# A change to a kernel

A Trainium2 kernel in raw Bass. Each change is traced through the code before it is run; then its result is given, and at the end why.

## The inputs

From the reference program:

~~~python
kernel_name = 'mk_metaformer_d2_conv_nhwc768_r2_f59fe3'
~~~

The reference program's inputs, by name, type and shape:

~~~text
x: float32 [1, 32, 32, 384]
L0_conv_qkv_w: float32 [1152, 384]
L0_conv_qkv_b: float32 [1152]
L0_conv_proj_w: float32 [384, 384]
L0_conv_proj_b: float32 [384]
L0_ffn_gate_w: float32 [8, 384]
L0_ffn_gate_b: float32 [8]
L0_ffn_w_fc: float32 [8, 1536, 384]
L0_ffn_b_fc: float32 [8, 1536]
L0_ffn_w_proj: float32 [8, 384, 1536]
L0_ffn_b_proj: float32 [8, 384]
L1_conv_wq: float32 [384, 384]
L1_conv_bq: float32 [384]
L1_conv_wk: float32 [384, 384]
L1_conv_bk: float32 [384]
L1_conv_wv: float32 [384, 384]
L1_conv_bv: float32 [384]
L1_conv_wo: float32 [384, 384]
L1_conv_bo: float32 [384]
L1_conv_attn_biases: float32 [12, 2]
L1_conv_ln1_g: float32 [384]
L1_conv_ln1_b: float32 [384]
L1_conv_ln3_g: float32 [384]
L1_conv_ln3_b: float32 [384]
L1_conv_w1: float32 [384, 1536]
L1_conv_b1: float32 [1536]
L1_conv_w2: float32 [1536, 384]
L1_conv_b2: float32 [384]
L1_ffn_gate_w: float32 [384, 6]
L1_ffn_gate_b: float32 [6]
L1_ffn_w1: float32 [6, 384, 1536]
L1_ffn_b1: float32 [6, 1536]
L1_ffn_w2: float32 [6, 1536, 384]
L1_ffn_b2: float32 [6, 384]
~~~

## The kernel

This version passes the check below. Parts that the changes do not touch are left out, as marked.

~~~python
from contextlib import ExitStack
import numpy as np
import concourse.bass as bass
from concourse import mybir
F32 = mybir.dt.float32
F32R = mybir.dt.float32r
BF16 = mybir.dt.bfloat16
U32 = mybir.dt.uint32
I32 = mybir.dt.int32
ALU = mybir.AluOpType
ACT = mybir.ActivationFunctionType
AX = mybir.AxisListType
P = 128
T = 1024
C = 384
W = C + 1
F = 1536
NT = T // P
NC_ = C // P
NF = F // P
H = 12
D = C // H
HPC = P // D
SCALE = float(D) ** -0.5
HALF = 512
NH = T // HALF
S = 32
V = P // S
ROPE = 8
E0, E1 = 8, 6
EM = 8
TOP = 2
TILES = (TOP * T + (P - 1) * EM) // P
CLEARED = TILES + 2
SLOTS = (TILES + EM + 1) * P
QUARTER = 256
NQ = T // QUARTER
HEADS = (0, 4, 8, 1, 2, 3, 5, 6, 7, 9, 10, 11)
DONE_AT = (5, 8, 11)
ROW_MAX = 96
P_RING = 3
LEAD = 14
NEG = 2
def build(nc, a, out):
    with ExitStack() as ctx:
        program(nc, a, out, ctx)
def maxima_order():
    order = []
    for h in range(H):
        for t in range(NT):
            order.append(("tile", h, t))
            if h and t == NEG - 1:
                order.append(("turn", h - 1, 0))
    order.append(("turn", H - 1, 0))
    return order
def program(nc, a, out, ctx):
    def sb(name, shape, dt=F32, where=ctx):
        return where.enter_context(nc.sbuf_tensor(name, shape, dt))
    def sem(name):
        return ctx.enter_context(nc.semaphore(name))
    grouped = [nc.dram_tensor(f"grouped{n}", (SLOTS, W), F32, kind="Internal").ap() for n in range(2)]
    token_out = nc.dram_tensor("token_out", (TOP * T + P, C), F32, kind="Internal").ap()
    LN_PE = {0: 0, 1: NT, 3: 2 * NT, 4: 3 * NT, 5: 4 * NT}
    XN = {k: NT * k for k in range(6)}
    x_res = sb("x_res", [P, NT, C])
    rows = sb("rows", [P, NT, W])
    flat = rows[:, :, 0:C]
    row_id = rows[:, :, C:W].bitcast(I32)
    xT = sb("xT", [P, NC_, T])
    xn = sb("xn", [P, 2, C])
    ident = sb("ident", [P, P])
    bn_raw = sb("bn_raw", [P, NT, 6])
    bn_mv = sb("bn_mv", [P, NT, 2])
    var_eps = sb("var_eps", [P, NT])
    std = sb("std", [P, NT])
    rstd0 = sb("rstd0", [P, NT])
    newton = sb("newton", [P, NT])
    rstd = sb("rstd", [P, NT])
    affine = sb("affine", [P, 2, 2, NC_])
    tri = sb("tri", [P, P])
    ones = sb("ones", [P, P])
    lanes = sb("lanes", [P, EM])
    limits = sb("limits", [P, EM - 1])
    ids = sb("ids", [P, TOP, NT], I32)
    attT = xT
    with ExitStack() as att:
        q_stack = sb("q_stack", [P, H, T], F32R, att)
        k_stack = sb("k_stack", [P, H, T], F32R, att)
        v_tok = sb("v_tok", [P, NT, C], F32, att)
        w_o = sb("w_o", [P, NC_, C], F32, att)
# ... lines 91 to 95 left out
        key_of = sb("key_of", [P, P], BF16, att)
        bias_of = sb("bias_of", [P, H, P], BF16, att)
        trig = sb("trig", [P, 2, NT, ROPE], F32, att)
        shift = sb("shift", [NT, 2, P], F32R, att)
        with ExitStack() as early:
            w_qkv = sb("w_qkv", [P, NC_, 3 * C], F32, early)
            b_qkv = sb("b_qkv", [P, 3 * C], F32, early)
            stage = sb("stage", [P, 2, 4, NC_, QUARTER], F32R, early)
            qk_tok = sb("qk_tok", [P, 2 * C], F32, early)
            rot = sb("rot", [P, 4, H, ROPE], F32, early)
# ... lines 106 to 123 left out
        before = sb("before", [P, EM, NT], F32, ff)
        count = sb("count", [P, EM], F32, ff)
        filled = sb("filled", [P, EM, EM - 1], F32, ff)
        tiles = sb("tiles", [P, 2, EM], F32, ff)
        tiles_upto = sb("tiles_upto", [P, EM], F32, ff)
        offset = sb("offset", [P, EM], F32, ff)
        place = sb("place", [P, NT, EM], F32, ff)
        picked = sb("picked", [P, TOP, NT, EM], F32, ff)
        slot_f = sb("slot_f", [P, TOP, NT], F32, ff)
        slot = sb("slot", [P, TOP, NT], U32, ff)
        plan = sb("plan", [1, 2, EM], mybir.dt.int32, ff)
        b1 = sb("b1", [P, 15, NF], F32, ff)
        b2 = sb("b2", [8, C], F32, ff)
        w_gate = sb("w_gate", [P, NC_, 8], F32, ff)
        b_gate = sb("b_gate", [P, 8], F32, ff)
        scores = sb("scores", [P, NT, 8], F32, ff)
        top = sb("top", [P, NT, 8], F32, ff)
        top_i = sb("top_i", [P, NT, 8], U32, ff)
        top_f = sb("top_f", [P, NT, 2], F32, ff)
        gates = sb("gates", [P, 4, NT], F32, ff)
        comb = sb("comb", [P, NT, 8], F32, ff)
        comb2 = sb("comb2", [P, NT, 8], F32, ff)
        combT = sb("combT", [8, T], F32, ff)
        ones_row = ones[0:1, :]
    bank = ctx.enter_context(nc.psum_tensor("bank", [P, 8, HALF], F32))
    G = {}
    def named(name):
        if name not in G:
            G[name] = sem(name)
        return G[name]
    loads = {}
    block = ctx.enter_context(nc.Block())
    @block.sync
    def _(sp):
        def load(name, dst, src):
            sp.dma_start(dst, src).then_inc(named(name), 16)
            loads[name] = loads.get(name, 0) + 16
        def attention_weights(n, pre):
            load(f"{pre}w", w_qkv[:, :, :], a[f"{pre}qkv"].rearrange("(c p) n -> p c n", p=P))
            load(f"{pre}w", b_qkv[:, :], a[f"{pre}bqkv"].partition_broadcast(P))
            load(f"{pre}w2", w_o[:, :, :], a[f"{pre}wo"].rearrange("(c p) n -> p c n", p=P))
            load(f"{pre}w2", b_o[:, :], a[f"{pre}bo"].partition_broadcast(P))
        def stacks(n, pre):
            for qr in range(NQ):
                sp.wait_ge(named(f"{pre}lo"), 2 * (qr + 1))
                tok = slice(qr * QUARTER, (qr + 1) * QUARTER)
                for j in range(HPC):
                    done = named(f"{pre}stack{qr % 2}" if j else f"{pre}first{qr % 2}")
                    for stack, rows, kind in ((q_stack, 0, 0), (q_stack, 1, 1), (q_stack, 2, 0),
                                              (k_stack, 0, 2), (k_stack, 1, 2), (k_stack, 2, 3)):
                        sp.dma_start(stack[D * rows:D * rows + D, j:H:HPC, tok].bitcast(F32),
                                     stage[D * j:D * j + D, qr % 2, kind, :, :].bitcast(F32)).then_inc(done, 16)
            for h in range(H):
                sp.wait_ge(named(f"{pre}shift"), h + 1)
                sp.dma_start(q_stack[ROW_MAX:ROW_MAX + 1, HEADS[h], :].rearrange("p (t q) -> p t q", t=NT).bitcast(F32),
                             shift[:, h % 2, :].bitcast(F32)).then_inc(named(f"{pre}shifted{h % 2}"), 16)
        def weights(name, at, w1_src, w2_src):
            sp.dma_start(w1[at][:, :, :], w1_src.rearrange("(c p) n -> p c n", p=P)).then_inc(named(name), 16)
            sp.dma_start(w2[at][:, :, :], w2_src.rearrange("(c p) n -> p c n", p=P)).then_inc(named(name + "2"), 16)
        def later_experts(pre, n_e, flip):
            src1 = a[f"{pre}w1"].rearrange("e k n -> (e k) n")
            src2 = a[f"{pre}w2"].rearrange("e k n -> (e k) n")
            sp.wait_ge(named("plan"), 1 + (pre == "l1"))
            with sp.Fori(1, n_e // 2) as pair:
                for s in range(2):
                    e = pair * 2 + s
                    through = sp.value_load(plan[0:1, 1, bass.ds(e - 1, 1)], min_val=1, max_val=TILES)
                    rows1 = src1[bass.ds(e * C, C), :]
                    rows2 = src2[bass.ds(e * F, F), :]
                    sp.wait_ge(named(f"{pre}y_mm"), through)
                    weights(f"{pre}w{s}_", s ^ flip, rows1, rows2)
        def collect(n, pre):
            sp.wait_ge(named("all_out"), n + 1)
            for q in range(NT // 2):
                for j in range(TOP):
                    r = T * j + 2 * P * q
                    sp.dma_start(y_got[:, j, 2 * q:2 * q + 2, :],
                                 token_out[r:r + 2 * P, :].rearrange("(t p) c -> p t c", p=P)
                                 ).then_inc(named(f"{pre}got{q}"), 16)
        for half in range(2):
            load("x_in", x_res[:, 4 * half:4 * half + 4, :],
                 a["x"][half * HALF:half * HALF + HALF, :].rearrange("(t p) c -> p t c", p=P))
        load("const", affine[:, :, :, :], a["affine"])
        attention_weights(0, "l0")
        stacks(0, "l0")
        sp.wait_ge(named("l0proj_add"), NT)
        load("ffc", b1[:, :, :], a["b1"])
        load("ffc", b2[:, :], a["l0b2"])
        load("ffc", w_gate[:, :, :], a["l0gate_w"].rearrange("(c p) n -> p c n", p=P))
        load("ffc", b_gate[:, :], a["l0gate_b"].partition_broadcast(P))
        for s in range(2):
            weights(f"l0w{s}_", s, a["l0w1"][s], a["l0w2"][s])
        later_experts("l0", E0, 0)
        collect(0, "l0")
        sp.wait_ge(named("l0mix"), NT)
        attention_weights(1, "l1")
        load("l1trig", trig[:, :, :, :], a["trig"])
        load("l1bias", variate[:, 0:2, :], a["attn_biases"].partition_broadcast(P))
        stacks(1, "l1")
        sp.wait_ge(named("l1proj_add"), NT)
        load("ffc", b1[:, :, :], a["b1"])
        load("ffc", b2[0:1, :], a["mlp_b2"])
        weights("mlpw", 0, a["mlp_w1"], a["mlp_w2"])
        weights("l1w0_", 1, a["l1w1"][0], a["l1w2"][0])
        sp.wait_ge(named("ff_add"), NT)
        load("ffc", b2[0:E1, :], a["l1b2"])
        load("ffc", w_gate[:, :, 0:E1], a["l1gate_w"].rearrange("(c p) n -> p c n", p=P))
# ... lines 231 to 234 left out
        for t in range(NT):
            sp.wait_ge(named("l1mix"), t + 1)
            sp.dma_start(out[t * P:(t + 1) * P, :], x_res[:, t, :]).then_inc(named("stored"), 16)
        sp.wait_ge(named("stored"), 16 * NT)
    TABLES = 8
    FFC = [64, 96, 144]
    def variate_tables(pool):
        done = named("vt")
        n = [0]
        def step(ins):
            n[0] += 1
            ins.then_inc(done, 1)
            pool.wait_ge(done, n[0])
        pool.wait_ge(named("l1bias"), 16)
        diff, p1, p2, p3 = (variate[:, i, :] for i in (2, 3, 4, 5))
        r1, r2 = (variate[:, i, :] for i in (6, 7))
        step(pool.tensor_tensor(diff, variate[:, 0, :], variate[:, 1, :], ALU.subtract))
        step(pool.tensor_scalar(diff, diff, float(D) ** 0.5, 0.0, ALU.mult, ALU.add))
        pieces = bias_of[:, 0, 0:3 * H].rearrange("p (i h) -> p i h", i=3)
        step(pool.tensor_copy(pieces[:, 0, :], diff))
        step(pool.tensor_copy(p1, pieces[:, 0, :]))
        step(pool.tensor_tensor(r1, diff, p1, ALU.subtract))
        step(pool.tensor_copy(pieces[:, 1, :], r1))
        step(pool.tensor_copy(p2, pieces[:, 1, :]))
        step(pool.tensor_tensor(r2, r1, p2, ALU.subtract))
        step(pool.tensor_copy(pieces[:, 2, :], r2))
        step(pool.tensor_copy(p3, pieces[:, 2, :]))
        own = variate[:, 8, :]
        for i, piece in ((9, p1), (10, p2), (11, p3)):
            lo = V * (i - 9)
            step(pool.affine_select(out=variate[:, i, :], in_=piece, compare_op=ALU.is_ge, fill=0.0, base=-lo,
                                    pattern=[[0, H]], channel_multiplier=1))
            step(pool.affine_select(out=variate[:, i, :], in_=variate[:, i, :], compare_op=ALU.is_ge, fill=0.0,
                                    base=lo + V - 1, pattern=[[0, H]], channel_multiplier=-1))
        step(pool.tensor_tensor(own, variate[:, 9, :], variate[:, 10, :], ALU.add))
        step(pool.tensor_tensor(own, own, variate[:, 11, :], ALU.add))
        step(pool.memset(key_of[:, :], 0.0))
        for i in range(3):
            for v in range(V):
                step(pool.affine_select(out=key_of[:, S * v:S * v + S], in_=key_of[:, S * v:S * v + S],
                                        compare_op=ALU.not_equal, fill=1.0, base=-(V * i + v),
                                        pattern=[[0, S]], channel_multiplier=1))
        for h in range(H):
            pool.tensor_scalar(bias_of[:, h, :], key_of[:, :], own[:, h:h + 1], None,
                               ALU.mult).then_inc(named("bias_of"), 1)
    def tables(pool):
        done = named("tables")
        pool.memset(tri[:, :], 0.0).then_inc(done, 1)
        pool.wait_ge(done, 1)
        pool.affine_select(out=tri[:, :], in_=tri[:, :], compare_op=ALU.is_ge, fill=1.0, base=0,
                           pattern=[[-1, P]], channel_multiplier=1).then_inc(done, 1)
        pool.memset(ones[:, :], 1.0).then_inc(done, 1)
        pool.iota(lanes[:, :], pattern=[[1, EM]], base=0, channel_multiplier=0,
                  allow_small_or_imprecise_dtypes=True).then_inc(done, 1)
        pool.iota(limits[:, :], pattern=[[P, EM - 1]], base=P, channel_multiplier=0,
                  allow_small_or_imprecise_dtypes=True).then_inc(done, 1)
        pool.iota(ids[:, :, :], pattern=[[T, TOP], [P, NT]], base=0, channel_multiplier=1).then_inc(done, 1)
        pool.memset(rows[:, 0, 0:C], 0.0).then_inc(done, 1)
        pool.iota(row_id[:, 0, :], pattern=[[0, 1]], base=TOP * T, channel_multiplier=1).then_inc(done, 1)
        pool.wait_ge(done, TABLES)
    def clear(pool):
        for n in range(2):
            pool.dma_start(grouped[n][0:CLEARED * P, :].rearrange("(t p) c -> p t c", p=P),
                           rows[:, 0, :].unsqueeze(1).to_broadcast([P, CLEARED, W])).then_inc(named("cleared"), 16)
    def exchange(pool, n, pre, n_e):
        pool.memset(y_tile[:, :], 0.0).then_inc(named("y_zero"), 1)
        pool.iota(id_out[:, :], pattern=[[0, 1]], base=TOP * T, channel_multiplier=1).then_inc(named("y_zero"), 1)
        pool.wait_ge(named("slots"), n + 1)
        for j in range(TOP):
            if j:
                pool.wait_ge(named("second_id"), n + 1)
            for t in range(NT):
                pool.indirect_dma_start(grouped[n][:, :], bass.IndirectOffsetOnAxis(ap=slot[:, j, t:t + 1], axis=0),
                                        rows[:, t, :], None).then_inc(named(f"{pre}sent"), 16)
        pool.wait_ge(named(f"{pre}sent"), 16 * TOP * NT)
        def send_y():
            pool.indirect_dma_start(token_out[:, :], bass.IndirectOffsetOnAxis(ap=id_out[:, 0:1], axis=0),
                                    y_tile[:, :], None).then_inc(named(f"{pre}y_out"), 16)
        loaded, read, y_sb = named(f"{pre}x_in"), named(f"{pre}x_read"), named(f"{pre}y_sb")
        pool.dma_start(x_tile[:, :], grouped[n][0:P, :]).then_inc(loaded, 16)
        pool.wait_ge(named("y_zero"), 2 * n + 2)
        pool.wait_ge(read, 1)
        pool.dma_start(x_tile[:, :], grouped[n][P:2 * P, :]).then_inc(loaded, 16)
        with pool.Fori(0, n_e) as e:
            n_tiles = pool.value_load(plan[0:1, 0, bass.ds(e, 1)], min_val=1, max_val=EM)
            first = pool.value_load(plan[0:1, 1, bass.ds(e, 1)], min_val=0, max_val=TILES - 1)
            with pool.Fori(0, n_tiles) as i:
                g = first + i
                src = grouped[n][bass.ds(g * P + 2 * P, P), :]
                pool.wait_ge(read, g + 2)
                pool.wait_ge(y_sb, g + 1)
                pool.dma_start(x_tile[:, :], src).then_inc(loaded, 16)
                send_y()
        pool.wait_ge(named("last_y"), n + 1)
        send_y()
    @block.gpsimd
    def _(pool):
        pool.memset(ident[:, :], 0.0).then_inc(named("id0"), 1)
        pool.wait_ge(named("id0"), 1)
        pool.affine_select(out=ident[:, :], in_=ident[:, :], compare_op=ALU.not_equal, fill=1.0, base=0,
                           pattern=[[-1, P]], channel_multiplier=1).then_inc(named("ident"), 1)
        pool.wait_ge(named("ident"), 1)
        tables(pool)
        for n, pre in enumerate(("l0", "l1")):
            if n:
                pool.wait_ge(named("l0mix"), NT)
            pool.memset(k_stack[ROW_MAX:ROW_MAX + 1, :, :].bitcast(F32), 1.0).then_inc(named("ones"), 1)
            pool.wait_ge(named("ones"), 2 * n + 1)
            pool.memset(ones_v[:, :], 1.0).then_inc(named("ones"), 1)
            if n:
                variate_tables(pool)
            pool.wait_ge(named("ones"), 2 * n + 2)
            acc = flat if n else x_res
            pool.wait_ge(named(f"{pre}w2"), 32)
            if not n:
                clear(pool)
            pool.wait_ge(named("xn"), NT * (4 if n else 1))
            for t in range(NT):
                pool.tensor_tensor(acc[:, t, :], acc[:, t, :], b_o[:, :], ALU.add).then_inc(named(f"{pre}bo"), 1)
            pool.wait_ge(named(f"{pre}proj_add"), NT)
            exchange(pool, n, pre, E1 if n else E0)
    @block.vector
    def _(dve):
        chain = [0]
        def step(ins):
            chain[0] += 1
            ins.then_inc(named("dve_chain"), 1)
            dve.wait_ge(named("dve_chain"), chain[0])
        def stats(src, t):
            step(dve.bn_stats(bn_raw[:, t, :], src[:, t, :]))
            dve.bn_aggr(bn_mv[:, t, :], bn_raw[:, t, :]).then_inc(named("stats"), 1)
        def normalize(k, src, eps, dst=None):
            dve.wait_ge(named("stats"), NT * (k + 1))
            dve.tensor_scalar(var_eps[:, :], bn_mv[:, :, 1], eps, None, ALU.add).then_inc(named("var"), 1)
            dve.wait_ge(named("std"), k + 1)
            step(dve.reciprocal(rstd0[:, :], std[:, :]))
            step(dve.tensor_tensor(newton[:, :], rstd0[:, :], rstd0[:, :], ALU.mult))
            step(dve.tensor_tensor(newton[:, :], newton[:, :], var_eps[:, :], ALU.mult))
            step(dve.tensor_scalar(newton[:, :], newton[:, :], -0.5, 1.5, ALU.mult, ALU.add))
            step(dve.tensor_tensor(rstd[:, :], newton[:, :], rstd0[:, :], ALU.mult))
            for t in range(NT):
                if k == 1 and t == 0:
                    dve.wait_ge(named("cleared"), 32)
                if dst is None:
                    if t >= 2:
                        dve.wait_ge(named("ln_tr"), LN_PE[k] + t - 1)
                to = dst[:, t, :] if dst is not None else xn[:, t % 2, :]
                dve.tensor_scalar(to, src[:, t, :], bn_mv[:, t, 0:1], rstd[:, t:t + 1],
                                  ALU.subtract, ALU.mult).then_inc(named("xn"), 1)
        def qkv(n, pre):
            dve.wait_ge(named(f"{pre}w"), 32)
            if n:
                dve.wait_ge(named("l1trig"), 16)
            for t in range(NT + 1):
                if t < NT:
                    b = 3 * (t % 2)
                    dve.wait_ge(named(f"{pre}qkv_mm"), t + 1)
                    if t:
                        dve.wait_ge(named(f"{pre}qk_tr"), t)
                    for i in range(2):
                        ins = dve.tensor_tensor(qk_tok[:, C * i:C * i + C], bank[:, b + i, 0:C],
                                                b_qkv[:, C * i:C * i + C], ALU.add)
                    if n:
                        step(ins)
                        ins = rope(t)
                    ins.then_inc(named(f"{pre}qk"), 1)
                    dve.tensor_tensor(v_tok[:, t, :], bank[:, b + 2, 0:C], b_qkv[:, 2 * C:3 * C],
                                      ALU.add).then_inc(named(f"{pre}v"), 1)
                if t:
                    u = t - 1
                    dve.wait_ge(named(f"{pre}hi"), u + 1)
                    if u % 2 == 0 and u >= 4:
                        dve.wait_ge(named(f"{pre}first{u // 2 % 2}"), 16 * 6 * (u // 4))
                        dve.wait_ge(named(f"{pre}stack{u // 2 % 2}"), 16 * 18 * (u // 4))
                    for i in range(2):
                        tok = slice(P * (u % 2), P * (u % 2) + P)
                        ins = dve.tensor_tensor(stage[:, u // 2 % 2, 2 * i + 1, :, tok],
                                                bank[:, 6 + i, 0:C].rearrange("p (c q) -> p c q", c=NC_),
                                                stage[:, u // 2 % 2, 2 * i, :, tok].bitcast(F32), ALU.subtract)
                    ins.then_inc(named(f"{pre}lo"), 1)
        def rope(t):
            cos = trig[:, 0, t, :].unsqueeze(1).to_broadcast([P, H, ROPE])
            sin = trig[:, 1, t, :].unsqueeze(1).to_broadcast([P, H, ROPE])
            for i in range(2):
                qk = qk_tok[:, C * i:C * i + C].rearrange("p (h d) -> p h d", h=H)
                x1, x2 = qk[:, :, 0:ROPE], qk[:, :, D // 2:D // 2 + ROPE]
                dve.tensor_tensor(rot[:, 0], x1, cos, ALU.mult)
                dve.tensor_tensor(rot[:, 1], x2, sin, ALU.mult)
                dve.tensor_tensor(rot[:, 2], x2, cos, ALU.mult)
                step(dve.tensor_tensor(rot[:, 3], x1, sin, ALU.mult))
                dve.tensor_tensor(x1, rot[:, 0], rot[:, 1], ALU.subtract)
                ins = dve.tensor_tensor(x2, rot[:, 2], rot[:, 3], ALU.add)
                if i == 0:
                    step(ins)
            return ins
        def attention(n, pre):
            order = maxima_order()
            at = [0]
            def maxima(count):
                for _ in range(count):
                    if at[0] == len(order):
                        return
                    kind, h, t = order[at[0]]
                    dve.wait_ge(named(f"{pre}mx_mm"), at[0] + 1)
                    pair = 2 * (at[0] % 2)
                    if kind == "tile":
                        ins = dve.tensor_reduce(row_max[:, h, t:t + 1], bank[:, pair:pair + 2, :], AX.XY, ALU.max)
                        ins.then_inc(named(f"{pre}mx_read"), 1)
                        if t == NT - 1:
                            dve.wait_ge(named(f"{pre}mx_read"), NT * (h + 1))
                            dve.tensor_scalar(neg_max[:, h, :], row_max[:, h, :], -1.0, None,
                                              ALU.mult).then_inc(named(f"{pre}neg"), 1)
                    else:
                        if h >= 2:
                            dve.wait_ge(named(f"{pre}shifted{h % 2}"), 16 * (h // 2))
                        dve.tensor_copy(shift[:, h % 2, :], bank[0:NT, pair, 0:P]).then_inc(named(f"{pre}shift"), 1)
                    at[0] += 1
            def divide(c, t):
                tok = slice(t * P, (t + 1) * P)
                step(dve.reciprocal(den[:, c, tok], den[:, c, tok]))
                dve.tensor_tensor(attT[:, c, tok], attT[:, c, tok], den[:, c, tok],
                                  ALU.mult).then_inc(named(f"{pre}att"), 1)
            maxima(LEAD)
# ... lines 458 to 469 left out
        def project(n, pre, acc):
            for t in range(NT):
                dve.wait_ge(named(f"{pre}proj"), t + 1)
                dve.wait_ge(named(f"{pre}bo"), NT)
                dve.tensor_tensor(acc[:, t, :], acc[:, t, :], bank[:, t % 4, 0:C],
                                  ALU.add).then_inc(named(f"{pre}proj_add"), 1)
                dve.wait_ge(named(f"{pre}proj_add"), t + 1)
                if n:
                    step(dve.tensor_tensor(x_res[:, t, :], x_res[:, t, :], acc[:, t, :], ALU.add))
                stats(acc, t)
# ... lines 480 to 524 left out
        def output_bias(k):
# ... lines 526 to 529 left out
            for j, gate in ((0, 3), (1, 2)):
                to = comb if j else comb2
                step(dve.tensor_tensor(to[:, :, :], pick[:, j],
                                       gates[:, gate, :].unsqueeze(2).to_broadcast([P, NT, EM]), ALU.mult))
# ... lines 534 to 544 left out
        def experts(k, pre, n_e):
            y_sb, y_out = named(f"{pre}y_sb"), named(f"{pre}y_out")
            def rows_in():
                return dve.tensor_copy(xT_tile[:, :, :], bank[:, 6, 0:C].rearrange("p (c q) -> p c q", c=NC_))
# ... lines 549 to 554 left out
            with dve.Fori(0, n_e) as e:
                n_tiles = dve.value_load(plan[0:1, 0, bass.ds(e, 1)], min_val=1, max_val=EM)
                first = dve.value_load(plan[0:1, 1, bass.ds(e, 1)], min_val=0, max_val=TILES - 1)
                with dve.Fori(0, n_tiles) as i:
                    g = first + i
                    dve.wait_ge(named(f"{pre}x_tr"), g + 2)
                    rows_in().then_inc(named(f"{pre}xT_sb"), 1)
# ... lines 562 to 577 left out
        def mix(k, pre, last):
            for t in range(NT):
                dve.wait_ge(named(f"{pre}got{t // 2}"), 32)
                step(dve.scalar_tensor_tensor(out=x_res[:, t, :], in0=y_got[:, 0, t, :], scalar=gates[:, 3, t:t + 1],
                                              in1=x_res[:, t, :], op0=ALU.mult, op1=ALU.add))
                dve.scalar_tensor_tensor(out=x_res[:, t, :], in0=y_got[:, 1, t, :], scalar=gates[:, 2, t:t + 1],
                                         in1=x_res[:, t, :], op0=ALU.mult, op1=ALU.add).then_inc(named(f"{pre}mix"), 1)
                dve.wait_ge(named(f"{pre}mix"), t + 1)
                if not last:
                    stats(x_res, t)
        def mlp():
            for t in range(NT):
                dve.wait_ge(named("ff_y"), t + 1)
                dve.tensor_tensor(x_res[:, t, :], x_res[:, t, :], bank[:, 4 + t % 2, 0:C],
                                  ALU.add).then_inc(named("ff_add"), 1)
                dve.wait_ge(named("ff_add"), t + 1)
                stats(x_res, t)
# ... lines 595 to 601 left out
        dve.wait_ge(named("l0proj_add"), NT)
        normalize(1, x_res, 1e-5, flat)
        gating(0, E0, FFC[0])
        routing(0, E0)
        output_bias(0)
        experts(0, "l0", E0)
        mix(0, "l0", False)
        normalize(2, x_res, 1e-6, flat)
        dve.wait_ge(named("xn"), 3 * NT)
        for t in range(NT):
            stats(flat, t)
        normalize(3, flat, 1e-5)
        qkv(1, "l1")
        attention(1, "l1")
        project(1, "l1", flat)
        dve.wait_ge(named("l1proj_add"), NT)
        normalize(4, flat, 1e-5)
        mlp()
        normalize(5, x_res, 1e-5, flat)
        gating(1, E1, FFC[2])
        routing(1, E1)
        output_bias(1)
        experts(1, "l1", E1)
        mix(1, "l1", True)
    @block.scalar
    def _(act):
        def root(k):
            act.wait_ge(named("var"), k + 1)
            act.activation(std[:, :], var_eps[:, :], ACT.Sqrt).then_inc(named("std"), 1)
        def to_xT(k, aff=None):
            if aff is not None:
                act.wait_ge(named("const"), 16)
            for t in range(NT):
                act.wait_ge(named("ln_tr"), LN_PE[k] + t + 1)
                tok = slice(t * P, (t + 1) * P)
                if aff is None:
                    ins = act.activation(xT[:, :, tok], bank[:, t % 4, 0:C].rearrange("p (c q) -> p c q", c=NC_),
                                         ACT.Copy)
                else:
                    for c in range(NC_):
                        ins = act.activation(xT[:, c, tok], bank[:, t % 4, c * P:(c + 1) * P], ACT.Identity,
                                             scale=affine[:, aff, 0, c:c + 1], bias=affine[:, aff, 1, c:c + 1])
                ins.then_inc(named("xT"), 1)
        def high_halves(n, pre):
            for t in range(NT):
                act.wait_ge(named(f"{pre}qk_tr"), t + 1)
                if t % 2 == 0 and t >= 4:
                    act.wait_ge(named(f"{pre}first{t // 2 % 2}"), 16 * 6 * (t // 4))
                    act.wait_ge(named(f"{pre}stack{t // 2 % 2}"), 16 * 18 * (t // 4))
                for i in range(2):
                    ins = act.activation(stage[:, t // 2 % 2, 2 * i, :, P * (t % 2):P * (t % 2) + P],
                                         bank[:, 6 + i, 0:C].rearrange("p (c q) -> p c q", c=NC_), ACT.Copy)
                ins.then_inc(named(f"{pre}hi"), 1)
        def softmax(n, pre):
            def keep(h, i):
                half, sums = divmod(i, 2)
                c, j = divmod(HEADS[h], HPC)
                to = den if sums else attT
                act.activation(to[D * j:D * j + D, c, half * HALF:half * HALF + HALF],
                               bank[D * i:D * i + D, 6 + (h + half) % 2, :],
                               ACT.Copy).then_inc(named(f"{pre}acc_copy"), 1)
            act.wait_ge(named(f"{pre}qkv_mm"), NT)
            for u in range(H * NT):
                h, kt = divmod(u, NT)
                act.wait_ge(named(f"{pre}st"), u + 1)
                if u >= P_RING:
                    act.wait_ge(named(f"{pre}pv"), u - P_RING + 1)
                act.activation(probs[:, u % P_RING, :], bank[:, 4:6, :].rearrange("p a b -> p (a b)"), ACT.Exp,
                               scale=SCALE).then_inc(named(f"{pre}exp"), 1)
                if h and 2 <= kt < 6:
                    act.wait_ge(named(f"{pre}pv"), NT * h)
                    keep(h - 1, kt - 2)
            act.wait_ge(named(f"{pre}pv"), NT * H)
            for i in range(4):
                keep(H - 1, i)
        def mlp_gelu():
            act.wait_ge(named("ffc"), FFC[1])
            for v in range(NH):
                for f in range(NF):
                    act.wait_ge(named("ff_h"), NF * v + f + 1)
                    act.activation(hT[:, v, f, :], bank[:, f % 4, :], ACT.Gelu,
                                   bias=b1[:, E0 + E1, f:f + 1]).then_inc(named("ff_g"), 1)
        def experts(k, pre, n_e, func, row):
            act.wait_ge(named("plan"), k + 1)
            with act.Fori(0, n_e) as e:
                n_tiles = act.value_load(plan[0:1, 0, bass.ds(e, 1)], min_val=1, max_val=EM)
                first = act.value_load(plan[0:1, 1, bass.ds(e, 1)], min_val=0, max_val=TILES - 1)
                with act.Fori(0, n_tiles) as i:
                    for f in range(NF):
                        act.wait_ge(named(f"{pre}h"), (first + i) * NF + (f + 1))
                        act.activation(hT[:, 0, f, 0:P], bank[:, f % 4, 0:P], func,
                                       bias=b1[:, bass.ds(e + row, 1), f]).then_inc(named(f"{pre}g"), 1)
        def gap(k):
            act.wait_ge(named("gap"), k + 1)
            act.activation(gates[:, 1, :], gates[:, 0, :], ACT.Exp).then_inc(named("gap_exp"), 1)
        root(0)
        to_xT(0)
        high_halves(0, "l0")
        softmax(0, "l0")
        root(1)
        to_xT(1)
# ... lines 703 to 710 left out
        to_xT(4, 1)
        mlp_gelu()
        root(5)
        to_xT(5)
        gap(1)
        experts(1, "l1", E1, ACT.Gelu, E0)
    @block.tensor
    def _(pe):
        def transposes(k):
            pe.wait_ge(named("ident"), 1)
            for t in range(NT):
                pe.wait_ge(named("xn"), XN[k] + t + 1)
                if t >= 4:
                    pe.wait_ge(named("xT"), LN_PE[k] + t - 3)
                tile = flat[:, t, :] if k in (1, 5) else xn[:, t % 2, :]
                for c in range(NC_):
                    ins = pe.transpose(bank[:, t % 4, c * P:(c + 1) * P], tile[:, c * P:(c + 1) * P], ident[:, :])
                ins.then_inc(named("ln_tr"), 1)
            pe.wait_ge(named("xT"), LN_PE[k] + NT)
        def qkv(n, pre):
            pe.wait_ge(named(f"{pre}w"), 32)
            for t in range(NT + 1):
                if t < NT:
                    b = 3 * (t % 2)
                    if t >= 2:
                        pe.wait_ge(named(f"{pre}v"), t - 1)
                    for i in range(3):
                        for c in range(NC_):
                            ins = pe.matmul(bank[:, b + i, 0:C], xT[:, c, t * P:(t + 1) * P],
                                            w_qkv[:, c, C * i:C * i + C], start=(c == 0), stop=(c == NC_ - 1))
                    ins.then_inc(named(f"{pre}qkv_mm"), 1)
                if t:
                    u = t - 1
                    pe.wait_ge(named(f"{pre}qk"), u + 1)
                    if u:
                        pe.wait_ge(named(f"{pre}lo"), u)
                    for i in range(2):
                        for c in range(NC_):
                            ins = pe.transpose(bank[:, 6 + i, c * P:(c + 1) * P],
                                               qk_tok[:, C * i + c * P:C * i + c * P + P], ident[:, :])
                    ins.then_inc(named(f"{pre}qk_tr"), 1)
            pe.wait_ge(named(f"{pre}lo"), NT)
            pe.wait_ge(named(f"{pre}v"), NT)
        def attention(n, pre):
            order = maxima_order()
            at = [0]
            for i in range(2):
                pe.wait_ge(named(f"{pre}first{i}"), 16 * 6 * NQ // 2)
            pe.wait_ge(named("ones"), 2 * (n + 1))
            if n:
                pe.wait_ge(named("bias_of"), H)
            def maxima(count):
                for _ in range(count):
                    if at[0] == len(order):
                        return
                    kind, h, t = order[at[0]]
                    if at[0] >= 2:
                        was, h2, t2 = order[at[0] - 2]
                        if was == "tile":
                            pe.wait_ge(named(f"{pre}mx_read"), NT * h2 + t2 + 1)
                        else:
                            pe.wait_ge(named(f"{pre}shift"), h2 + 1)
                    pair = 2 * (at[0] % 2)
                    tok = slice(t * P, (t + 1) * P)
                    head = HEADS[h]
                    if kind == "tile":
                        if h == NC_ and t == 0:
                            for i in range(2):
                                pe.wait_ge(named(f"{pre}stack{i}"), 16 * 18 * NQ // 2)
                        own = t // (HALF // P)
                        for half in range(NH):
                            diag = n and half == own
                            ins = pe.matmul(bank[:, pair + half, :], q_stack[0:ROW_MAX, head, tok],
                                            k_stack[0:ROW_MAX, head, half * HALF:half * HALF + HALF],
                                            start=True, stop=not diag)
                            if diag:
                                o = t * P - own * HALF
                                ins = pe.matmul(bank[:, pair + half, o:o + P], bias_of[:, head, :], key_of[:, :],
                                                start=False, stop=True)
                    else:
                        pe.wait_ge(named(f"{pre}neg"), h + 1)
                        ins = pe.transpose(bank[0:NT, pair, 0:P], neg_max[:, h, :], ident[:, :])
                    ins.then_inc(named(f"{pre}mx_mm"), 1)
                    at[0] += 1
            def values(u):
                h, kt = divmod(u, NT)
                pe.wait_ge(named(f"{pre}exp"), u + 1)
                if kt == 0 and h >= 2:
                    pe.wait_ge(named(f"{pre}acc_copy"), 4 * (h - 1))
                head = HEADS[h]
                for half in range(NH):
                    b = 6 + (h + half) % 2
                    p = probs[:, u % P_RING, half * HALF:half * HALF + HALF]
                    o = 64 * half
                    pe.matmul(bank[o:o + D, b, :], v_tok[:, kt, D * head:D * head + D], p,
                              start=(kt == 0), stop=(kt == NT - 1))
                    ins = pe.matmul(bank[o + D:o + 2 * D, b, :], ones_v[:, :], p,
                                    start=(kt == 0), stop=(kt == NT - 1))
                ins.then_inc(named(f"{pre}pv"), 1)
            maxima(LEAD)
            for u in range(H * NT):
                h, kt = divmod(u, NT)
                head = HEADS[h]
                if kt == 0:
                    pe.wait_ge(named(f"{pre}shifted{h % 2}"), 16 * (h // 2 + 1))
                if u:
                    pe.wait_ge(named(f"{pre}exp"), u)
                own = kt // (HALF // P)
                for half in range(NH):
                    diag = n and half == own
                    ins = pe.matmul(bank[:, 4 + half, :], k_stack[0:ROW_MAX + 1, head, kt * P:(kt + 1) * P],
                                    q_stack[0:ROW_MAX + 1, head, half * HALF:half * HALF + HALF],
                                    start=True, stop=not diag)
                    if diag:
                        o = kt * P - own * HALF
                        ins = pe.matmul(bank[:, 4 + half, o:o + P], key_of[:, :], bias_of[:, head, :],
                                        start=False, stop=True)
                ins.then_inc(named(f"{pre}st"), 1)
# ... lines 829 to 832 left out
        def project(n, pre):
            pe.wait_ge(named(f"{pre}w2"), 32)
            for t in range(NT):
                pe.wait_ge(named(f"{pre}att"), NT * (NC_ - 1) + t + 1)
                if t >= 4:
                    pe.wait_ge(named(f"{pre}proj_add"), t - 3)
                for c in range(NC_):
                    ins = pe.matmul(bank[:, t % 4, 0:C], attT[:, c, t * P:(t + 1) * P], w_o[:, c, :],
                                    start=(c == 0), stop=(c == NC_ - 1))
                ins.then_inc(named(f"{pre}proj"), 1)
# ... lines 843 to 868 left out
        def experts(k, pre, n_e, flip):
            def turn():
                for c in range(NC_):
                    ins = pe.transpose(bank[:, 6, c * P:(c + 1) * P], x_tile[:, c * P:(c + 1) * P], ident[:, :])
                ins.then_inc(named(f"{pre}x_tr"), 1)
# ... lines 874 to 876 left out
            with pe.Fori(0, n_e // 2) as pair:
                for s in range(2):
                    w1_, w2_ = w1[s ^ flip], w2[s ^ flip]
                    n_tiles = pe.value_load(plan[0:1, 0, bass.ds(pair * 2 + s, 1)], min_val=1, max_val=EM)
                    first = pe.value_load(plan[0:1, 1, bass.ds(pair * 2 + s, 1)], min_val=0, max_val=TILES - 1)
                    with pe.Fori(0, n_tiles) as i:
                        g = first + i
                        pe.wait_ge(named(f"{pre}w{s}_"), pair * 16 + 16)
                        pe.wait_ge(named(f"{pre}xT_sb"), g + 1)
# ... lines 886 to 904 left out
            def hidden(half):
                for f in range(NF):
                    if half or f >= 4:
                        pe.wait_ge(named("ff_g"), NF * half + f - 3)
                    for c in range(NC_):
                        ins = pe.matmul(bank[:, f % 4, :], w1[0][:, c, f * P:(f + 1) * P],
                                        xT[:, c, half * HALF:half * HALF + HALF], start=(c == 0), stop=(c == NC_ - 1))
                    ins.then_inc(named("ff_h"), 1)
            def outputs(half):
                for i in range(NT // NH):
                    t = NT // NH * half + i
                    if t >= 2:
                        pe.wait_ge(named("ff_add"), t - 1)
                    pe.matmul(bank[:, 4 + t % 2, 0:C], ones_row[:, :], b2[0:1, :], start=True, stop=False)
                    for f in range(NF):
                        if i == 0:
                            pe.wait_ge(named("ff_g"), NF * half + f + 1)
                        ins = pe.matmul(bank[:, 4 + t % 2, 0:C], hT[:, half, f, i * P:(i + 1) * P],
                                        w2[0][:, f, :], start=False, stop=(f == NF - 1))
                    ins.then_inc(named("ff_y"), 1)
# ... lines 925 to 945 left out
def kernel(**inputs):
# ... lines 947 to 949 left out
    def turned(w):
        return np.ascontiguousarray(np.swapaxes(w, -1, -2))
    def by_channel(v, n):
        return np.ascontiguousarray(np.moveaxis(v.reshape(v.shape[:-1] + (n, P)), -1, 0))
    half = D // 2
    pair = np.arange(ROPE, dtype=np.float32)
    angles = np.arange(T, dtype=np.float32)[:, None] / (np.float32(10000.0) ** (np.float32(2.0) * pair / np.float32(D)))
    trig = np.stack([np.cos(angles), np.sin(angles)]).astype(np.float32).reshape(2, NT, P, ROPE).transpose(2, 0, 1, 3)
    arrays = {
        "x": i["x"].reshape(T, C),
        "trig": trig,
        "affine": np.stack([by_channel(np.stack([i["L1_conv_ln1_g"], i["L1_conv_ln1_b"]]), NC_),
                            by_channel(np.stack([i["L1_conv_ln3_g"], i["L1_conv_ln3_b"]]), NC_)], axis=1),
        "l0qkv": turned(i["L0_conv_qkv_w"]), "l0bqkv": i["L0_conv_qkv_b"],
        "l0wo": turned(i["L0_conv_proj_w"]), "l0bo": i["L0_conv_proj_b"],
        "l0gate_w": turned(i["L0_ffn_gate_w"]), "l0gate_b": i["L0_ffn_gate_b"],
        "l0w1": turned(i["L0_ffn_w_fc"]), "l0w2": turned(i["L0_ffn_w_proj"]), "l0b2": i["L0_ffn_b_proj"],
        "b1": by_channel(np.concatenate([i["L0_ffn_b_fc"], i["L1_ffn_b1"], i["L1_conv_b1"][None]]), NF),
        "l1qkv": np.concatenate([i["L1_conv_wq"], i["L1_conv_wk"], i["L1_conv_wv"]], axis=1),
# ... lines 969 to 977 left out
    aps = {k[3:]: nc.dram_tensor(k, v.shape, mybir.dt.from_np(v.dtype), kind="ExternalInput").ap()
           for k, v in arrays.items()}
    out = nc.dram_tensor("out_x", (T, C), F32, kind="ExternalOutput").ap()
# ... lines 981 to 984 left out
~~~

## The check

Each version is built for the chip and then run in the instruction-level simulator with its race detector on. The run must end, and the outputs must be finite and agree with the reference within bounds. A version can fail by a data race, a semaphore race, a deadlock, NaN or inf, wrong values, a read of memory that it has not written, or a refusal by the build. The simulator fills memory that was never written with NaN and refuses most reads of bytes that still belong to an earlier tile.

## Change 1, to the kernel above

~~~diff
--- before.py
+++ after.py
@@ -37,6 +37,8 @@
 NQ = T // QUARTER
 HEADS = (0, 4, 8, 1, 2, 3, 5, 6, 7, 9, 10, 11)
 DONE_AT = (5, 8, 11)
+POOL_HEADS = 2
+ROW_DMAS = 4 * (HPC - 1) - (POOL_HEADS - 1)
 ROW_MAX = 96
 P_RING = 3
 LEAD = 14
@@ -169,9 +171,10 @@
                 tok = slice(qr * QUARTER, (qr + 1) * QUARTER)
                 for j in range(HPC):
                     done = named(f"{pre}stack{qr % 2}" if j else f"{pre}first{qr % 2}")
-                    for stack, rows, kind in ((q_stack, 0, 0), (q_stack, 1, 1), (q_stack, 2, 0),
-                                              (k_stack, 0, 2), (k_stack, 1, 2), (k_stack, 2, 3)):
-                        sp.dma_start(stack[D * rows:D * rows + D, j:H:HPC, tok].bitcast(F32),
+                    by_pool = j < POOL_HEADS
+                    for stack, block_at, kind in ((q_stack, 1, 1), (q_stack, 2, 0), (k_stack, 2, 3),
+                                                  (k_stack, 1, 2))[:3 if by_pool else 4]:
+                        sp.dma_start(stack[D * block_at:D * block_at + D, j:H:HPC, tok].bitcast(F32),
                                      stage[D * j:D * j + D, qr % 2, kind, :, :].bitcast(F32)).then_inc(done, 16)
             for h in range(H):
                 sp.wait_ge(named(f"{pre}shift"), h + 1)
@@ -327,6 +330,15 @@
                 send_y()
         pool.wait_ge(named("last_y"), n + 1)
         send_y()
+    def middle_rows(pool, pre):
+        for t in range(NT):
+            pool.wait_ge(named(f"{pre}hi"), t + 1)
+            for j in range(POOL_HEADS):
+                ins = pool.tensor_copy(k_stack[D:2 * D, j:H:HPC, t * P:(t + 1) * P],
+                                       stage[D * j:D * j + D, t // 2 % 2, 2, :,
+                                             P * (t % 2):P * (t % 2) + P].bitcast(F32))
+                ins.then_inc(named(f"{pre}pool_rows"), 1)
+        pool.wait_ge(named(f"{pre}pool_rows"), POOL_HEADS * NT)
     @block.gpsimd
     def _(pool):
         pool.memset(ident[:, :], 0.0).then_inc(named("id0"), 1)
@@ -343,11 +355,14 @@
             pool.memset(ones_v[:, :], 1.0).then_inc(named("ones"), 1)
             if n:
                 variate_tables(pool)
+                pool.wait_ge(named("bias_of"), H)
             pool.wait_ge(named("ones"), 2 * n + 2)
+            if not n:
+                pool.wait_ge(named("l0w2"), 32)
+                clear(pool)
+            middle_rows(pool, pre)
             acc = flat if n else x_res
             pool.wait_ge(named(f"{pre}w2"), 32)
-            if not n:
-                clear(pool)
             pool.wait_ge(named("xn"), NT * (4 if n else 1))
             for t in range(NT):
                 pool.tensor_tensor(acc[:, t, :], acc[:, t, :], b_o[:, :], ALU.add).then_inc(named(f"{pre}bo"), 1)
@@ -404,8 +419,8 @@
                     u = t - 1
                     dve.wait_ge(named(f"{pre}hi"), u + 1)
                     if u % 2 == 0 and u >= 4:
-                        dve.wait_ge(named(f"{pre}first{u // 2 % 2}"), 16 * 6 * (u // 4))
-                        dve.wait_ge(named(f"{pre}stack{u // 2 % 2}"), 16 * 18 * (u // 4))
+                        dve.wait_ge(named(f"{pre}first{u // 2 % 2}"), 16 * 3 * (u // 4))
+                        dve.wait_ge(named(f"{pre}stack{u // 2 % 2}"), 16 * ROW_DMAS * (u // 4))
                     for i in range(2):
                         tok = slice(P * (u % 2), P * (u % 2) + P)
                         ins = dve.tensor_tensor(stage[:, u // 2 % 2, 2 * i + 1, :, tok],
@@ -646,12 +661,22 @@
             for t in range(NT):
                 act.wait_ge(named(f"{pre}qk_tr"), t + 1)
                 if t % 2 == 0 and t >= 4:
-                    act.wait_ge(named(f"{pre}first{t // 2 % 2}"), 16 * 6 * (t // 4))
-                    act.wait_ge(named(f"{pre}stack{t // 2 % 2}"), 16 * 18 * (t // 4))
+                    act.wait_ge(named(f"{pre}first{t // 2 % 2}"), 16 * 3 * (t // 4))
+                    act.wait_ge(named(f"{pre}stack{t // 2 % 2}"), 16 * ROW_DMAS * (t // 4))
+                    act.wait_ge(named(f"{pre}act_rows"), 2 * (t - 2))
+                    act.wait_ge(named(f"{pre}pool_rows"), 2 * (t - 2))
                 for i in range(2):
                     ins = act.activation(stage[:, t // 2 % 2, 2 * i, :, P * (t % 2):P * (t % 2) + P],
                                          bank[:, 6 + i, 0:C].rearrange("p (c q) -> p c q", c=NC_), ACT.Copy)
                 ins.then_inc(named(f"{pre}hi"), 1)
+                act.wait_ge(named(f"{pre}hi"), t + 1)
+                for j in range(HPC):
+                    for stack, kind in ((q_stack, 0), (k_stack, 2)):
+                        ins = act.activation(stack[0:D, j:H:HPC, t * P:(t + 1) * P],
+                                             stage[D * j:D * j + D, t // 2 % 2, kind, :,
+                                                   P * (t % 2):P * (t % 2) + P].bitcast(F32), ACT.Copy)
+                    if j in (0, HPC - 1):
+                        ins.then_inc(named(f"{pre}act_rows"), 1)
         def softmax(n, pre):
             def keep(h, i):
                 half, sums = divmod(i, 2)
@@ -755,7 +780,9 @@
             order = maxima_order()
             at = [0]
             for i in range(2):
-                pe.wait_ge(named(f"{pre}first{i}"), 16 * 6 * NQ // 2)
+                pe.wait_ge(named(f"{pre}first{i}"), 16 * 3 * NQ // 2)
+            for by in ("act_rows", "pool_rows"):
+                pe.wait_ge(named(f"{pre}{by}"), 2 * NT - 1)
             pe.wait_ge(named("ones"), 2 * (n + 1))
             if n:
                 pe.wait_ge(named("bias_of"), H)
@@ -776,7 +803,9 @@
                     if kind == "tile":
                         if h == NC_ and t == 0:
                             for i in range(2):
-                                pe.wait_ge(named(f"{pre}stack{i}"), 16 * 18 * NQ // 2)
+                                pe.wait_ge(named(f"{pre}stack{i}"), 16 * ROW_DMAS * NQ // 2)
+                            for by in ("act_rows", "pool_rows"):
+                                pe.wait_ge(named(f"{pre}{by}"), 2 * NT)
                         own = t // (HALF // P)
                         for half in range(NH):
                             diag = n and half == own
~~~

### Trace

1. The hunks, in order.
   - Constants: `POOL_HEADS = 2`, `ROW_DMAS = 4 * (HPC - 1) - (POOL_HEADS - 1)`.
   - SP `stacks`: fewer DMAs per j, from `stage` into `q_stack`/`k_stack`, on sems `first{0,1}`, `stack{0,1}`.
   - New `middle_rows` on GpSimd: reads `stage` kind 2, writes `k_stack[D:2*D]`, sem `pool_rows`.
   - GpSimd main: new wait on `bias_of`; `clear` moved earlier with the `l0w2` wait; `middle_rows` called before the `bo` adds.
   - DVE `qkv`: thresholds 3 and `ROW_DMAS`.
   - ACT `high_halves`: the same thresholds, waits on `act_rows`/`pool_rows`, a self wait on `hi`, and eight copies per t into `stack[0:D]`.
   - PE `attention`: new thresholds and waits on `act_rows`/`pool_rows`, at the start and at h == NC_.

2. Is every row block still written once? Before: q blocks 0,1,2 took kinds 0,1,0 and k blocks 0,1,2 took kinds 2,2,3. Now the DMA list is (q,1,1), (q,2,0), (k,2,3), (k,1,2), cut to three for j < 2. ACT writes q block 0 from kind 0 and k block 0 from kind 2 for all four j. GpSimd writes k block 1 from kind 2 for j = 0,1; DMA does so for j = 2,3. All six blocks are covered for each j, with no overlap, and row 96 keeps its memset and shift DMA.

3. DMA counts. `first` takes j = 0: 3 DMAs, 48 per quarter. `stack` takes j = 1: 3, j = 2: 4, j = 3: 4, so 11. `ROW_DMAS` = 4·3 − 1 = 11. Each parity has two quarters: PE waits 16·3·4//2 = 96 and 16·11·4//2 = 352, both exact totals. At u = 4 and 6, u//4 = 1, giving 48 and 176: exactly the first quarter of that parity.
   Could quarter 2's increments fill a wait meant for quarter 0? Quarter 2 is issued only after `sp.wait_ge(named(f"{pre}lo"), 2 * (qr + 1))` = 6. That needs DVE past u = 4, and `hi` 5 puts ACT past its own t = 4 wait. No mixing is possible.

4. New semaphore counts. In `middle_rows` the `then_inc` sits inside the j loop: 2 per t, 16 in all. On ACT, `if j in (0, HPC - 1)` gives 2 per t, 16 in all. The final `pool.wait_ge(..., POOL_HEADS * NT)` = 16 agrees.

5. Indices. At t = 0: `stack[0:32, j:12:4, 0:128]` is [32, 3, 128]; the source `stage[32j:32j+32, 0, kind, :, 0:128]` is [32, 3, 128]. At t = 5: slot 5//2 % 2 = 0, columns 128:256, tokens 640:768. Quarter 2 spans tokens 512:768 in slot 0, so they match. At t = 7: slot 1, columns 128:256, tokens 896:1024. Head 4c + j is channel group c, partition group j, as the DMA form had it.

6. Read after write of `stage` highs. ACT now reads what it has just written. The Trainium skill's scalar page gives a stale read only for an accumulator output used as the next scale operand; here a wait is present anyway: `act.wait_ge(named(f"{pre}hi"), t + 1)` follows the increment. The pair i = 0, 1 shares one increment on the second, and ACT is strict FIFO. GpSimd waits `hi` t + 1 as well.

7. Write after read of `stage` highs. At t = 4 ACT overwrites slot 0, columns 0:128. Readers of t = 0 and 1:
   - DMAs of quarter 0, covered by 48 and 176;
   - DVE low halves, covered because those DMAs waited on `lo` 2;
   - ACT copies, covered by `act_rows` ≥ 2·(4−2) = 4, the j = 3 copy of t = 1;
   - GpSimd, covered by `pool_rows` ≥ 4.
   
   At t = 5 the other half of slot 0 is rewritten, whose readers were the t = 1 ones already waited for. At t = 6 the threshold is 8, so t = 2 and 3 are done. DVE rewrites kinds 1 and 3, which neither ACT nor GpSimd reads; the missing pool wait on DVE opens nothing.

8. Do the PE reads see finished rows? The first heads are 0, 4, 8, all j = 0. `2 * NT - 1` = 15. For ACT, 15 is the j = 0 increment of t = 7, attached to the k copy with the q copy ahead of it in FIFO. For GpSimd, 15 is j = 0 of t = 7, each increment firing when all eight cores are done. At h == 3 (head 1) the waits become 16 on both. ACT's j = 1, 2 copies carry no increment but precede the j = 3 one. Score matmuls of head position h come after `shifted`, hence after that head's maxima, so they inherit the order.

9. Deadlock. ACT at t = 4 depends on `pool_rows` 4, hence on GpSimd reaching `middle_rows`. Layer 0: it waits `ones` 2, its own, and `l0w2` 32, loaded by `attention_weights(0)` before `stacks`. `clear` only issues DMAs, with no wait on their completion. Layer 1: `l0mix` precedes, and `variate_tables` waits `l1bias` 16, which SP loads before `stacks(1)`. The `bias_of` wait is on GpSimd's own twelve increments. `hi` 1 and 2 need nothing from GpSimd. No cycle.
   The `bo` adds come later than before, but `project` on DVE waits `bo` only after attention, while `middle_rows` needs only `hi`.

10. Moved `clear`. It reads `rows[:, 0, :]`, whose `tables` writes ended with `pool.wait_ge(done, TABLES)`. DVE still waits `cleared` 32 before writing `flat`. The move drops no wait.

11. Aliased memory. The attention stacks share space with the feed-forward buffers in some arrangement (declarations partly left out). In layer 1 ACT writes the stacks after `l1qk_tr`, hence after `l1w`, which SP issues only after `l0mix` NT; GpSimd waits `l0mix` itself. Going the other way, the feed-forward loads wait `l0proj_add`, which needs `bo` NT, issued after `middle_rows`, and the projection, after PE's 16-valued waits.
    Could a buffer reusing `stage` be written while GpSimd still reads j = 1 of t = 7? That reader is awaited at h == 3, exactly where the j > 0 DMAs reading the same bytes were awaited before. Any reuse ordered after those DMAs is ordered after this reader too.

12. Operand legality. ACT shifts partitions 32j to 0; `keep` already moves between quadrants on ACT. GpSimd j = 0 reads partitions 0:32 and writes 32:64, starting on quadrant boundaries, all in SBUF, no PSUM. The Trainium skill's GPSIMD page says each core works on its own 16 partitions and does not say whether a start may differ between input and output. No printed GpSimd instruction has such a shift, so this is the least supported operand. Nothing printed rejects it.
    Outputs are F32R from values already written as F32R, so rounding again changes nothing, and the f32r matmul operands have rounding producers.

13. Pool neighbours. In `middle_rows` no instruction reads what the previous one wrote; `key_of`, `bias_of` and `own` are finished by `step` waits and are not touched. The `bo` adds touch other buffers. Four semaphores are added, and the printed names stay under the 256 on the core, of which some are reserved.

14. Weighing. Every removed DMA has a replacement, and thresholds match their totals. The riskiest new access is ACT's rewrite of `stage` at t = 4 against GpSimd's read, closed by `act.wait_ge(named(f"{pre}pool_rows"), 2 * (t - 2))`. What remains open is the partition shift on GpSimd. The forecast is a pass.

Verdict before the run: it passes the check (chance of passing: 84 in 100).

### Result

The version passed the check.

## Why change 1 passed

A near version failed with a data race:

~~~text
RaceCondition: Serialization hazard (Pool instruction with Q7 core 2 writing SBUF partitions 32-47 then Pool instruction with Q7 core 0 writing SBUF partitions 32-47): the earlier instruction is Pool instruction #151 and engine Pool is only synchronized with Pool instructions through #139 when the current instruction issues; two Q7 cores both reading, or both writing, the same 16 SBUF partitions at the same time can corrupt data and hang the Pool engine (seen on trn2 hardware). Make the Pool engine wait for the earlier instruction's completion before it issues the current one.
Earlier instruction:
[cut]
~~~

From that version to this one:

~~~diff
--- before.py
+++ after.py
@@ -356,4 +356,5 @@
             if n:
                 variate_tables(pool)
+                pool.wait_ge(named("bias_of"), H)
             pool.wait_ge(named("ones"), 2 * n + 2)
             if not n:
~~~

The easiest break is on the Pool queue, where `variate_tables` hands over to `middle_rows` in layer 1. The twelve `bias_of` writes are issued bare, with no `step`. They start at partition 0, so core 2 writes partitions 32-47. The new copy writes `k_stack[D:2 * D, ...]`, which starts at partition 32, so core 0 writes 32-47.

The rule comes from the message: two Q7 cores both writing the same 16 partitions must be separated by a wait on the earlier completion. It goes by partition, so different buffers do not help. That the queue does not order the cores is also what the Trainium skill's GPSIMD page warns, though for a read of another core's write.

The near version lacked `pool.wait_ge(named("bias_of"), H)`. Its message has Pool synchronized through #139 and blames #151. The gap of 12 equals H, so #151 is likely the last `bias_of` write (the instruction listing is cut). The added line waits for all twelve.

The other edges hold too. `ones` 2 precedes the copies in layer 0. Within `middle_rows` every write starts at 32, and the j = 0 and j = 1 reads cover different partitions. The closing `POOL_HEADS * NT` wait, 16, precedes the `bo` adds, which start at partition 0.

The trace in hindsight. The forecast was right. Its counts and `stage` ordering (steps 3, 4, 7, 8) hold on recount, but the core hazard was missed.

Step 13 is false: "`key_of`, `bias_of` and `own` are finished by `step` waits". The `bias_of` writes have no `step`; only the added wait finishes them. Its "The `bo` adds touch other buffers" is true but closes nothing, since the hazard goes by partition; the wait on 16 closes it.

Step 6 credits "The Trainium skill's scalar page" with the stale accumulator read; that stands on the VectorE page.

Step 9 saw the `bias_of` wait only as a deadlock question. Its "`hi` 1 and 2 need nothing from GpSimd" is too broad, since the transposes before them use `ident`, which GpSimd writes; that write stands earlier on the Pool queue, so there is still no cycle. Step 12's doubt, the partition shift on GpSimd, is settled for the build and simulator; a chip run is not run. Step 11 rested partly on left-out declarations.

To carry over. When a change adds GpSimd compute instructions whose operands start at a different partition from their queue neighbours, map each core's 16 partitions from each operand's start, and check for a completion wait at both edges, even when the buffers differ.
